# A change to a kernel

A Trainium2 kernel in Tile for eight cores. Each change is traced through the code before it is run; then its result is given, and at the end why.

## The reference

~~~python
import numpy as np
import jax
import jax.numpy as jnp
def _softmax(x, axis=-1):
    return jax.nn.softmax(x, axis=axis)
def _gelu(x):
    return jax.nn.gelu(x, approximate=True)
def _silu(x):
    return jax.nn.silu(x)
def _sigmoid(x):
    return jax.nn.sigmoid(x)
def _layernorm(x, axis=-1, eps=1e-05):
    m = jnp.mean(x, axis=axis, keepdims=True)
    v = jnp.var(x, axis=axis, keepdims=True)
    return (x - m) / jnp.sqrt(v + eps)
def _scatter_add(tgt, idx, src, axis=0):
    return tgt.at[idx].add(src)
def _segment_sum(src, seg, n):
    return jax.ops.segment_sum(src, seg, n)
kernel_name = 'mk_adaln_d1_jaxref_r4_cf851a'
def setup_float32(seed: int=0):
    np.random.seed(seed)
    _w = jnp.asarray
    def _L0_attn_setup():
        import jax, jax.numpy as jnp
        import numpy as np
        B, SQ, H = (2, 512, 512)
        NH = 16
        HN = H // NH
        key = jax.random.key(0)
        ks = jax.random.split(key, 6)
        query = jax.random.normal(ks[0], (B, SQ, H), dtype=jnp.float32)
        k_in = jax.random.normal(ks[1], (B, SQ, H), dtype=jnp.float32)
        v_in = jax.random.normal(ks[2], (B, SQ, H), dtype=jnp.float32)
        Wqkv = jax.random.normal(ks[3], (3 * H, H), dtype=jnp.float32) * (1.0 / np.sqrt(H))
        Wproj = jax.random.normal(ks[4], (H, H), dtype=jnp.float32) * (1.0 / np.sqrt(H))
        bproj = jnp.zeros((H,), dtype=jnp.float32)
        return {'query': query, 'key': k_in, 'value': v_in, 'Wqkv': Wqkv, 'Wproj': Wproj, 'bproj': bproj}
    _L0_attn_in = _L0_attn_setup()
    def _L0_ffn_setup():
        import jax, jax.numpy as jnp
        import numpy as np
        B, S, D, H = (4, 512, 512, 2048)
        def fwht(x):
            orig_shape = x.shape
            n = orig_shape[-1]
            x = x.reshape(-1, n)
            h = 1
            while h < n:
                xb = x.reshape(-1, n // (2 * h), 2, h)
                a = xb[:, :, 0, :]
                b = xb[:, :, 1, :]
                x = jnp.stack([a + b, a - b], axis=2).reshape(-1, n)
                h *= 2
            scale = jnp.asarray(1.0 / np.sqrt(n), dtype=x.dtype)
            return (x * scale).reshape(orig_shape)
        key = jax.random.key(0)
        kx, k1, k2, k3 = jax.random.split(key, 4)
        x = jax.random.normal(kx, (B, S, D), dtype=jnp.float32)
        W1 = jax.random.normal(k1, (H, D), dtype=jnp.float32) * (1.0 / np.sqrt(D))
        W2 = jax.random.normal(k2, (D, H), dtype=jnp.float32) * (1.0 / np.sqrt(H))
        W3 = jax.random.normal(k3, (H, D), dtype=jnp.float32) * (1.0 / np.sqrt(D))
        return {'x': x, 'W1': W1, 'W2': W2, 'W3': W3}
    _L0_ffn_in = _L0_ffn_setup()
    _L0_c = _w((lambda *s: np.random.randn(*s).astype(np.float32) * 0.05)(2, 512))
    _L0_wmod = _w((lambda *s: np.random.randn(*s).astype(np.float32) * 0.05)(512, 6 * 512) * 512 ** (-0.5))
    _d = {'L0_attn_query': _L0_attn_in['query'], 'L0_attn_key': _L0_attn_in['key'], 'L0_attn_value': _L0_attn_in['value'], 'L0_attn_Wqkv': _L0_attn_in['Wqkv'], 'L0_attn_Wproj': _L0_attn_in['Wproj'], 'L0_attn_bproj': _L0_attn_in['bproj'], 'L0_ffn_W1': _L0_ffn_in['W1'], 'L0_ffn_W2': _L0_ffn_in['W2'], 'L0_ffn_W3': _L0_ffn_in['W3'], 'L0_c': _L0_c, 'L0_wmod': _L0_wmod}
    _x0 = _d['L0_attn_query']
    _d['L0_attn_query'] = jax.random.normal(jax.random.fold_in(jax.random.key(0), 1), (2, 2048, 512), dtype=_x0.dtype)
    del _x0
    return _d
def reference_float32(L0_attn_query, L0_attn_key, L0_attn_value, L0_attn_Wqkv, L0_attn_Wproj, L0_attn_bproj, L0_ffn_W1, L0_ffn_W2, L0_ffn_W3, L0_c, L0_wmod):
    def _L0_attn_ref(query, key, value, Wqkv, Wproj, bproj):
        import jax, jax.numpy as jnp
        import numpy as np
        B, SQ, H = (2, 512, 512)
        NH = 16
        HN = H // NH
        b, sq, h = query.shape
        nh, hn = (NH, HN)
        norm = 1.0 / jnp.sqrt(jnp.asarray(hn, query.dtype))
        x = jnp.transpose(query, (1, 0, 2)).reshape(sq * b, h)
        mixed = x @ Wqkv.T
        mixed = mixed.reshape(sq, b, nh, 3, hn)
        q = mixed[..., 0, :]
        k = mixed[..., 1, :]
        v = mixed[..., 2, :]
        q = q.reshape(sq, b * nh, hn).transpose(1, 0, 2)
        k = k.reshape(sq, b * nh, hn).transpose(1, 0, 2)
        v = v.reshape(sq, b * nh, hn).transpose(1, 0, 2)
        attn = jnp.einsum('gqd,gkd->gqk', q, k) * norm
        attn = jax.nn.softmax(attn, axis=-1)
        ctx = jnp.einsum('gqk,gkd->gqd', attn, v)
        ctx = ctx.reshape(nh, b, sq, hn)
        ctx = jnp.transpose(ctx, (2, 1, 0, 3)).reshape(sq * b, h)
        out = ctx @ Wproj.T + bproj
        out = out.reshape(sq, b, h)
        return jnp.transpose(out, (1, 0, 2))
    def _L0_ffn_ref(x, W1, W2, W3):
        import jax, jax.numpy as jnp
        import numpy as np
        B, S, D, H = (4, 512, 512, 2048)
        def fwht(x):
            orig_shape = x.shape
            n = orig_shape[-1]
            x = x.reshape(-1, n)
            h = 1
            while h < n:
                xb = x.reshape(-1, n // (2 * h), 2, h)
                a = xb[:, :, 0, :]
                b = xb[:, :, 1, :]
                x = jnp.stack([a + b, a - b], axis=2).reshape(-1, n)
                h *= 2
            scale = jnp.asarray(1.0 / np.sqrt(n), dtype=x.dtype)
            return (x * scale).reshape(orig_shape)
        up_gate = jnp.einsum('bsd,hd->bsh', x, W1)
        up_lin = jnp.einsum('bsd,hd->bsh', x, W3)
        hidden = jax.nn.silu(up_gate) * up_lin
        hidden = fwht(hidden)
        out = jnp.einsum('bsh,dh->bsd', hidden, W2)
        return out
    x = L0_attn_query
    mod = (_silu(L0_c) @ L0_wmod).reshape(L0_c.shape[0], 6, 1, -1)
    sa, ca, ga, sb, cb, gb = (mod[:, 0], mod[:, 1], mod[:, 2], mod[:, 3], mod[:, 4], mod[:, 5])
    ga = (2 * (ga >= 0) - 1) * jnp.maximum(jnp.abs(ga), 0.25)
    gb = (2 * (gb >= 0) - 1) * jnp.maximum(jnp.abs(gb), 0.25)
    h = _layernorm(x, axis=-1) * (1 + ca) + sa
    x = x + ga * _L0_attn_ref(h, L0_attn_key, L0_attn_value, L0_attn_Wqkv, L0_attn_Wproj, L0_attn_bproj)
    h = _layernorm(x, axis=-1) * (1 + cb) + sb
    x = x + gb * _L0_ffn_ref(h, L0_ffn_W1, L0_ffn_W2, L0_ffn_W3)
    return x
_drawn_inputs = setup_float32
def setup_float32(seed=0):
    import zlib
    import numpy as np
    out = dict(_drawn_inputs(seed))
    spreads = {'L0_attn_bproj': (0.0, 1.191)}
    factors = {'L0_attn_Wqkv': 3.951, 'L0_attn_Wproj': 3.93}
    for name, (base, spread) in spreads.items():
        noise = np.random.default_rng([zlib.crc32(name.encode()), seed]).standard_normal(out[name].shape)
        drawn = base * np.exp(spread * noise) if base else spread * noise
        out[name] = jnp.asarray(drawn.astype(out[name].dtype))
    for name, factor in factors.items():
        out[name] = (out[name] * factor).astype(out[name].dtype)
    return out
def setup_inputs():
    return {k: jnp.asarray(v).astype(jnp.bfloat16) for k, v in setup_float32(0).items()}
def reference(**inputs):
    out = reference_float32(**{k: v.astype(jnp.float32) for k, v in inputs.items()})
    return jax.tree.map(lambda v: v.astype(jnp.bfloat16), out)
~~~

## The kernel

This version passes the check below. Parts that the changes do not touch are left out, as marked.

~~~python
import contextlib
import numpy as np
import ml_dtypes
import concourse.bass as bass
import concourse.tile as tile
from concourse import mybir
BF = mybir.dt.bfloat16
F32 = mybir.dt.float32
AF = mybir.ActivationFunctionType
ALU = mybir.AluOpType
ET = mybir.EngineType
GROUPS = [list(range(8))]
NORM = 1.0 / float(np.sqrt(32.0))
SHIFT = 62.0
EPS = 1e-5
PIECES = [(0, 64), (512, 64), (1024, 64), (1536, 64)]
PIECE_OF = [0, 0, 1, 1, 2, 2, 3, 3]
LAST_QC = (1, 3, 5, 7)
def input_shard_spec():
    eight = ("core_a", "core_b", "hbm")
    return {
        "L0_ffn_W1": (eight, None),
        "L0_ffn_W3": (eight, None),
        "L0_ffn_W2": (eight, None),
        "L0_attn_Wproj": (eight, None),
    }
def _hadamard(n):
    h = np.ones((1, 1), np.float32)
    while h.shape[0] < n:
        h = np.block([[h, h], [h, -h]])
    return h
def kernel(tc, ins, outs):
# ... lines 33 to 45 left out
    with contextlib.ExitStack() as st:
        const = st.enter_context(tc.sbuf_pool(name="const", bufs=1))
        work = st.enter_context(tc.sbuf_pool(name="work", bufs=2))
        ppool = st.enter_context(tc.sbuf_pool(name="ppool", bufs=2))
        psum = st.enter_context(tc.psum_pool(name="psum", bufs=1))
        pv = {}
        spool = [None, None]
        rot = [["MA", "MB"], 0]
        held = [None]
        def open_phase(name, banks):
            if spool[0] is not None:
                spool[1].close()
            spool[1] = contextlib.ExitStack()
            spool[0] = spool[1].enter_context(tc.psum_pool(name=name, bufs=1))
            rot[0] = banks
            rot[1] = 0
        slow = {}
        last = [None]
        now = [0]
        pending = {}
        def mtile(shape, dtype, name):
            banks = rot[0]
            order = [banks[(rot[1] + i) % len(banks)] for i in range(len(banks))]
            order = [t for t in order if t != held[0]]
            tag = next((t for t in order if slow.get(t, 0) <= now[0]), order[0])
            rot[1] = banks.index(tag) + 1
            last[0] = tag
            slow.pop(tag, None)
            if tag in pending:
                pending.pop(tag)()
            return (psum if tag == "MA" else spool[0]).tile(shape, dtype, name=name, tag=tag)
        def hold():
            held[0] = last[0]
        def release():
            held[0] = None
        st.callback(lambda: spool[1].close())
        open_phase("psA", ["MA", "MC"])
        xb = [const.tile([128, 8, 512], BF, name=f"xb{i}", tag="og", bufs=2) for i in range(2)]
        wm = [const.tile([128, 4, 512], BF, name=f"wm{i}", tag="fw", bufs=2) for i in range(2)]
        wmr = const.tile([128, 4, 256], BF, name="wmr")
        call = const.tile([12, 128], BF, name="call")
        ident = const.tile([128, 128], BF, name="ident")
        had = const.tile([128, 128], BF, name="had")
        bp = const.tile([1, 512], BF, name="bp")
        xr = const.tile([128, 4, 512], BF, name="xr")
        def load_x(eng, n0, n):
            eng.dma_start(
                out=xb[n0 // 8][:, n0 % 8 : n0 % 8 + n, :],
                in_=xf[bass.ds(b_own * 2048 + 128 * n0, 128 * n), :].rearrange("(n p) d -> p n d", p=128),
            )
# ... lines 96 to 104 left out
        WT = const.tile([128, 4, 4, 96], BF, name="WT")
# ... lines 106 to 111 left out
        mhalf = const.tile([128, 4], F32, name="mhalf")
        nc.vector.memset(mhalf[:], -0.5)
        Vaug = const.tile([128, 16, 4, 33], BF, name="Vaug")
        nc.vector.memset(Vaug[:, :, :, 32:33], 1.0)
        ones = const.tile([1, 128], BF, name="ones")
        nc.vector.memset(ones[:], 1.0)
        warm = const.tile([128, 512], BF, name="warm")
        nc.vector.memset(warm[:], 0.0)
        hT = const.tile([128, 4, 2048], BF, name="hT")
        mv = const.tile([128, 16, 2], F32, name="mv")
        KT = const.tile([128, 2048], BF, name="KT")
        QT = const.tile([128, 2048], BF, name="QT")
        WR = const.tile([128, 4, 3, 128], BF, name="WR")
        sT = const.tile([128, 12], BF, name="sT")
        msc = const.tile([128, 8], F32, name="msc")
        def pe_warm(n):
            wt = psum.tile([128, 512], F32, name="wt", tag="PV")
            for _ in range(n):
                nc.tensor.matmul(wt[:], warm[:, 0:128], warm[:], start=True, stop=True)
        xns = {}
        def ln_chunk(j):
            xc = xb[j // 2][:, 4 * (j % 2) : 4 * (j % 2) + 4, :]
            xn = work.tile([128, 4, 512], BF, name="xn")
            stt = work.tile([128, 4, 6], F32, name="stt")
            ve = work.tile([128, 4], F32, name="ve")
            rs = work.tile([128, 4], F32, name="rs")
# ... lines 138 to 152 left out
        def h_chunk(j, engs):
            xn = xns.pop(j)
            for c2 in range(2):
                T = mtile([128, 2, 512], BF, "T")
# ... lines 157 to 178 left out
        def mod_own():
            th = const.tile([12, 128], F32, name="th")
            nc.scalar.activation(out=th[:], in_=call[:], func=AF.Tanh, scale=0.5)
            sl = const.tile([12, 128], F32, name="sl")
            slb = const.tile([12, 128], BF, name="slb")
# ... lines 184 to 202 left out
        def reorder_w():
            for t, eng in ((1, nc.scalar), (0, nc.gpsimd), (2, nc.scalar)):
                o = WR[:, :, t, :].rearrange("p c (i d) -> p c i d", i=4)
                i = WT[:, :, :, 32 * t : 32 * t + 32]
                if eng is nc.scalar:
                    eng.copy(o, i)
                else:
                    eng.tensor_copy(o, i)
        W13s = const.tile([128, 2, 4, 256], BF, name="W13s")
        W2s = const.tile([128, 16, 64], BF, name="W2s")
        Wps = const.tile([128, 4, 64], BF, name="Wps")
        W13 = const.tile([128, 8, 2, 4, 256], BF, name="W13")
        W2g = const.tile([128, 8, 16, 64], BF, name="W2g")
        PM = const.tile([128, 8, 512], BF, name="PM")
        pms = const.tile([128, 512], BF, name="pms")
        ga = const.tile([128, 512], F32, name="ga")
        gb = const.tile([128, 512], F32, name="gb")
        cb1 = const.tile([128, 512], F32, name="cb1")
        sb = const.tile([128, 512], F32, name="sb")
        def broadcast(dst, src, pattern="R p f -> S p R f", stream=None):
            with tc.collective(replica_groups=GROUPS, shared_outs=[dst], sems=1, stream=stream) as cc:
                inc = cc.remote_dma_broadcast_einops(dst, src, remote_sem=cc.sems[0], repeat=pattern)
                cc.wait_inc(cc.sems[0], inc, acquire=[dst])
        def weights_load():
            nc.sync.dma_start_transpose(out=W2s[:], in_=ins["L0_ffn_W2"][:, :])
            nc.sync.dma_start_transpose(out=Wps[:], in_=ins["L0_attn_Wproj"][:, :])
            nc.sync.dma_start_transpose(out=W13s[:, 0], in_=ins["L0_ffn_W1"][:, :])
            nc.sync.dma_start_transpose(out=W13s[:, 1], in_=ins["L0_ffn_W3"][:, :])
            nc.sync.dma_start(out=had[:], in_=had_d[:, :])
            nc.sync.dma_start(
                out=wmr[:], in_=wmod[:, bass.ds(pid * 256 + 1024, 256)].rearrange("(k p) n -> p k n", p=128)
            )
            nc.sync.dma_start(out=bp[:], in_=ins["L0_attn_bproj"][:].unsqueeze(0))
            for p, (q0, T) in enumerate(PIECES):
                for b in range(2):
                    nc.sync.dma_start(out=xr[64 * b : 64 * b + T, p, :], in_=x[b, bass.ds(pid * T + q0, T), :])
        W2h = const.tile([128, 16, 64], BF, name="W2h")
        had16 = [None]
        def weights_gp():
            srep = const.tile([128, 4, 2, 64], BF, name="srep")
            cur = W2s
            for s in range(4):
                h = 1 << s
                nxt = const.tile([128, 16, 64], BF if s == 3 else F32, name=f"fw{s}", tag="fw", bufs=2)
                cv = cur[:].rearrange("p (a two h) d -> p a two h d", two=2, h=h)
                nv = nxt[:].rearrange("p (a two h) d -> p a two h d", two=2, h=h)
                nc.gpsimd.tensor_tensor(nv[:, :, 0], cv[:, :, 0], cv[:, :, 1], ALU.add)
                yield
                nc.gpsimd.tensor_tensor(nv[:, :, 1], cv[:, :, 0], cv[:, :, 1], ALU.subtract)
                yield
                cur = nxt
            had16[0] = (srep, cur)
            for k in range(4):
                nc.gpsimd.tensor_copy(srep[:, k, 0, :], sT[:, 4 + k : 5 + k].to_broadcast([128, 64]))
                nc.gpsimd.tensor_copy(srep[:, k, 1, :], sT[:, 8 + k : 9 + k].to_broadcast([128, 64]))
            nc.gpsimd.tensor_copy(pms[:, 0:256], Wps[:].rearrange("p a b -> p (a b)"))
            yield
        def weights_w13():
            broadcast(
                W13[:].rearrange("p r a b c -> p r (a b c)"), W13s[:].rearrange("p a b c -> p (a b c)")
            )
        def weights_pe():
            srep, cur = had16[0]
            ps_r = mtile([128, 256], F32, "ps_r")
            for k in range(4):
                nc.tensor.matmul(ps_r[:], srep[:, k, :, :], wmr[:, k, :], start=(k == 0), stop=(k == 3))
            nc.vector.tensor_copy(pms[:, 256:512], ps_r[:])
            yield ("c", 1024)
            for hh in range(2):
                ps_h = mtile([128, 8, 64], F32, "ps_h")
                nc.tensor.matmul(ps_h[:], had[:], cur[:, 8 * hh : 8 * hh + 8, :], start=True, stop=True)
                nc.vector.tensor_copy(W2h[:, 8 * hh : 8 * hh + 8, :], ps_h[:])
                yield ("c", 512)
            broadcast(PM[:], pms[:])
            broadcast(W2g[:].rearrange("p r a b -> p r (a b)"), W2h[:].rearrange("p a b -> p (a b)"))
        def weights_post():
            mods = PM[:, :, 256:512].rearrange("p (m h) f -> p m h f", h=2)
            def guard(dst, m):
                sg = work.tile([128, 512], F32, name="sg", tag="tA")
                d = dst[:].rearrange("p (h f) -> p h f", h=2)
                s_ = sg[:].rearrange("p (h f) -> p h f", h=2)
                nc.vector.tensor_scalar(s_, mods[:, m], 0.0, 0.5, op0=ALU.is_ge, op1=ALU.subtract)
                nc.vector.scalar_tensor_tensor(d, mods[:, m], -1.0, mods[:, m], op0=ALU.mult, op1=ALU.max)
                nc.vector.scalar_tensor_tensor(d, d, 0.25, s_, op0=ALU.max, op1=ALU.mult)
            guard(ga, 0)
            guard(gb, 3)
            nc.gpsimd.tensor_copy(sb[:].rearrange("p (h f) -> p h f", h=2), mods[:, 1])
            nc.gpsimd.tensor_scalar(
                cb1[:].rearrange("p (h f) -> p h f", h=2), mods[:, 2], 1.0, None, op0=ALU.add
            )
        def proj_t(t, j, dst):
            for ch in range(4):
                nc.tensor.matmul(
                    dst, WR[:, ch, t, :], hT[:, ch, 512 * j : 512 * j + 512], start=(ch == 0), stop=(ch == 3)
                )
        def k_chunk(j, dst, eng=None):
            proj_t(1, j, dst)
            if eng == "a":
                nc.scalar.copy(KT[:, 512 * j : 512 * j + 512], dst)
            else:
                nc.vector.tensor_copy(KT[:, 512 * j : 512 * j + 512], dst)
        def q_chunk(j, dst, eng=None):
            proj_t(0, j, dst)
            nc.vector.tensor_copy(QT[:, 512 * j : 512 * j + 512], dst)
        def v_chunk(j, dst, eng=None):
            for t in range(4):
                n = 4 * j + t
                for ch in range(4):
                    nc.tensor.matmul(
                        dst[:, 128 * t : 128 * t + 128],
                        hT[:, ch, 128 * n : 128 * n + 128],
                        WR[:, ch, 2, :],
                        start=(ch == 0),
                        stop=(ch == 3),
                    )
            o = Vaug[:, 4 * j : 4 * j + 4, :, 0:32]
            i = dst.rearrange("p (t h d) -> p t h d", t=4, h=4)
            if eng == "a":
                nc.scalar.copy(o, i)
            else:
                nc.vector.tensor_copy(o, i)
        hid = const.tile([128, 16, 128], BF, name="hid")
# ... lines 325 to 328 left out
        NA = 32
        NG = len(units) // 2
        groups = [units[2 * i : 2 * i + 2] for i in range(NG)]
        rstat = const.tile([128, 2, 8], F32, name="rstat")
        nc.vector.memset(rstat[:], 1.0)
        send = [const.tile([128, 8, 64], BF, name=f"send{J}") for J in range(4)]
        recv = [const.tile([128, 8, 64], BF, name=f"recv{J}") for J in range(4)]
        P_tiles = {}
        fillers = []
        urgent = []
        events = []
        S_tiles = {}
        def emit_qk(gs, nbuf):
            for g in gs:
                S_tiles[g] = spool[0].tile([128, 2, 512], F32, name="S", tag=f"S{g % nbuf}")
            for kk in range(2):
                for g in gs:
                    for u, (qc, ktp, h) in enumerate(groups[g]):
                        kt = 2 * ktp + kk
                        nc.tensor.matmul(
                            S_tiles[g][:, u, 256 * kk : 256 * kk + 256],
                            KT[32 * h : 32 * h + 32, 128 * kt : 128 * kt + 128],
                            QT[32 * h : 32 * h + 32, 256 * qc : 256 * qc + 256],
                            start=True,
                            stop=True,
                        )
        def emit_exp(g):
            P = ppool.tile([128, 2, 512], BF, name="P", bufs=5)
            nc.scalar.activation(out=P[:], in_=S_tiles.pop(g)[:], func=AF.Exp, scale=NORM, bias=-SHIFT)
            P_tiles[g] = P
        def emit_pv(g):
            P = P_tiles.pop(g)
            for u, (qc, ktp, h) in enumerate(groups[g]):
                if ktp == 0 and h == 0:
                    pool, tag = (spool[0], "MB") if qc == 1 else (psum, "PV")
                    pv[qc] = pool.tile([128, 2, 4, 33], F32, name="PV", tag=tag)
                for kk in range(2):
                    for qb in range(2):
                        kt = 2 * ktp + kk
                        nc.tensor.matmul(
                            pv[qc][:, qb, h, :],
                            P[:, u, 256 * kk + 128 * qb : 256 * kk + 128 * qb + 128],
                            Vaug[:, kt, h, :],
                            start=(kt == 0 and h == 0 and qb == 0),
                            stop=(kt == 15 and h == 3 and qb == 1),
                            skip_group_check=True,
                        )
                if ktp == 7 and h == 3:
                    finish_pv(qc)
                    events.append((NA if qc == 1 else now[0] + 1, finish_qc, qc))
                    if qc in LAST_QC:
                        events.append((now[0] + 6, start_ffn, PIECE_OF[qc]))
                    if qc in (2, 4):
                        urgent.append(q_filler(qc // 2 + 1))
        def start_ffn(p):
            urgent.append(ffn_a(p))
            fillers.append(ffn_b(p, now[0] + 6))
        norm_ctx = {}
        bad = const.tile([128, 16], BF, name="bad")
        bads = const.tile([128, 8, 16], BF, name="bads")
        flag = const.tile([1, 1], mybir.dt.int32, name="flag")
        def guard_send():
            nc.vector.tensor_scalar(bad[:, 0:8], rstat[:, 0, :], 1e30, None, op0=ALU.is_gt)
            nc.vector.tensor_scalar(bad[:, 8:16], rstat[:, 1, :], 1e-30, None, op0=ALU.is_lt)
            broadcast(bads[:], bad[:], stream="bad")
        def guard_flag():
            pb = mtile([1, 128], F32, "pb")
            nc.tensor.matmul(
                pb[:], Vaug[:, 0, 0, 32:33], bads[:].rearrange("p r f -> p (r f)"), start=True, stop=True
            )
            fm = work.tile([1, 1], F32, name="fm", bufs=1)
            nc.vector.tensor_reduce(fm[:], pb[:], axis=mybir.AxisListType.X, op=ALU.max)
            nc.vector.tensor_scalar(flag[:], fm[:], 1.0, None, op0=ALU.min)
        def exact_attention(qt):
            ctx = work.tile([128, 4, 32], BF, name="ctxs", tag="ctx")
            for h in range(4):
                r = slice(32 * h, 32 * h + 32)
                S = spool[0].tile([128, 2048], F32, name="SS", tag="SS")
# ... lines 407 to 414 left out
                mx = work.tile([128, 1], F32, name="mx", bufs=1)
                nc.vector.tensor_reduce(mx[:], S[:], axis=mybir.AxisListType.X, op=ALU.max)
                nb = work.tile([128, 1], F32, name="nb", bufs=1)
                nc.vector.tensor_scalar(nb[:], mx[:], -NORM, None, op0=ALU.mult)
                P = const.tile([128, 2048], BF, name="Ps", tag="og", bufs=2)
                nc.scalar.activation(out=P[:], in_=S[:], func=AF.Exp, scale=NORM, bias=nb[:])
                PT = const.tile([128, 16, 128], BF, name="PTs", tag="og", bufs=2)
                for k2 in range(2):
                    tp = spool[0].tile([128, 8, 128], BF, name="tps", tag="TT")
                    for k in range(8):
                        kt = 8 * k2 + k
                        nc.tensor.transpose(tp[:, k, :], P[:, 128 * kt : 128 * kt + 128], ident[:])
                    nc.vector.tensor_copy(PT[:, 8 * k2 : 8 * k2 + 8, :], tp[:])
                p = psum.tile([128, 33], F32, name="pvs", tag="PV")
                for kt in range(16):
                    nc.tensor.matmul(p[:], PT[:, kt, :], Vaug[:, kt, h, :], start=(kt == 0), stop=(kt == 15))
                rl = work.tile([128, 1], F32, name="rls", bufs=1)
                nc.vector.reciprocal(rl[:], p[:, 32:33])
                nc.vector.tensor_scalar(ctx[:, h, :], p[:, 0:32], rl[:], None, op0=ALU.mult)
            pt = mtile([128, 128], BF, "pts")
            nc.tensor.transpose(pt[:], ctx[:].rearrange("p h d -> p (h d)"), ident[:])
            s0 = 2 * (qt % 4)
            nc.vector.tensor_copy(send[qt // 4][:, s0 : s0 + 2, :].rearrange("p s t -> p (s t)"), pt[:])
        def finish_pv(qc):
            p = pv.pop(qc)
            rl = work.tile([128, 8], F32, name="rl")
            nc.vector.reciprocal(rl[:], p[:, :, :, 32].rearrange("p a b -> p (a b)"))
            ctx = work.tile([128, 2, 4, 32], BF, name="ctx")
            nc.vector.tensor_tensor(
                ctx[:].rearrange("p a b d -> p (a b) d"),
                p[:, :, :, 0:32].rearrange("p a b d -> p (a b) d"),
                rl[:].unsqueeze(2).to_broadcast([128, 8, 32]),
                ALU.mult,
            )
            nc.vector.tensor_tensor(rstat[:, 0, :], rstat[:, 0, :], rl[:], ALU.max)
            nc.vector.tensor_tensor(rstat[:, 1, :], rstat[:, 1, :], rl[:], ALU.min)
            norm_ctx[qc] = ctx
        def finish_qc(qc):
            ctx = norm_ctx.pop(qc)
            pt = psum.tile([128, 256], BF, name="pt", tag="PV")
            for qb in range(2):
                nc.tensor.transpose(
                    pt[:, 128 * qb : 128 * qb + 128], ctx[:, qb].rearrange("p h d -> p (h d)"), ident[:]
                )
            p = PIECE_OF[qc]
            nc.vector.tensor_copy(
                send[p][:, 4 * (qc % 2) : 4 * (qc % 2) + 4, :].rearrange("p s t -> p (s t)"), pt[:]
            )
            if qc in LAST_QC:
                exchange(p)
        def exchange(p):
            with tc.collective(replica_groups=GROUPS, shared_outs=[recv[p][:]], sems=1) as cc:
                inc = cc.remote_dma_broadcast_einops(
                    recv[p][:], send[p][:], remote_sem=cc.sems[0], rearrange="R p S f -> S p R f"
                )
                cc.wait_inc(cc.sems[0], inc, acquire=[recv[p][:]])
        x2s, h2s, ready_at = {}, {}, {}
        sides = []
        posts = []
        direct = [False]
        def ffn_a(J):
            t0 = work.tile([128, 512], F32, name="t0", tag="tA")
            x2 = work.tile([128, 512], F32, name="x2", bufs=3)
            m0 = mtile([128, 512], F32, "m0")
            for ch in range(4):
                nc.tensor.matmul(
                    m0[:],
                    recv[J][:, 2 * ch : 2 * ch + 2, :],
                    PM[:, :, 64 * ch : 64 * ch + 64],
                    start=(ch == 0),
                    stop=False,
                )
            nc.tensor.matmul(m0[:], ones[:], bp[:], start=False, stop=True)
            nc.vector.tensor_tensor(t0[:], m0[:], ga[:], ALU.mult)
            yield ("c", 2560)
            sides.append(ln2(J, t0, x2))
        def ln2(J, t0, x2):
            nc.vector.scalar_tensor_tensor(x2[:], t0[:], 2.0, xr[:, J, :], op0=ALU.mult, op1=ALU.add)
            s6 = work.tile([128, 6], F32, name="s6")
            m2 = work.tile([128, 2], F32, name="m2")
            nc.vector.bn_stats(s6[:], x2[:])
            nc.vector.bn_aggr(m2[:], s6[:])
            v2 = work.tile([128, 1], F32, name="v2")
            r2 = work.tile([128, 1], F32, name="r2")
            nc.vector.tensor_scalar(v2[:], m2[:, 1:2], EPS, None, op0=ALU.add)
            nc.gpsimd.tensor_tensor(r2[:], v2[:], mhalf[:, 0:1], ALU.pow)
            yield
            t1 = work.tile([128, 512], F32, name="t1", tag="tA")
            h2 = work.tile([128, 512], BF, name="h2", bufs=3)
            nc.vector.scalar_tensor_tensor(t1[:], x2[:], m2[:, 0:1], cb1[:], op0=ALU.subtract, op1=ALU.mult)
            nc.vector.scalar_tensor_tensor(h2[:], t1[:], r2[:], sb[:], op0=ALU.mult, op1=ALU.add)
            x2s[J], h2s[J] = x2, h2
            ready_at[J] = now[0]
            yield
        def ffn_b(J, slot):
            yield ("until", slot)
            while not direct[0] and (J not in h2s or now[0] <= ready_at[J]):
                yield ("wait", 1)
            x2, h2 = x2s.pop(J), h2s.pop(J)
            T = 64
            mt = mtile([128, 4, 128], BF, "mt")
            for ch in range(4):
                nc.tensor.transpose(mt[:, ch, :], h2[:, 128 * ch : 128 * ch + 128], ident[:])
            h2T = work.tile([128, 4, 128], BF, name="h2T")
            nc.vector.tensor_copy(h2T[:], mt[:])
            yield ("wait", 1)
            for i in range(8):
                m = mtile([128, 2, 2, 128], F32, "mgu")
                hold()
                for w in range(2):
                    for q in range(2):
                        for ch in range(4):
                            nc.tensor.matmul(
                                m[:, w, q, :],
                                W13[:, i, w, ch, 128 * q : 128 * q + 128],
                                h2T[:, ch, :],
                                start=(ch == 0),
                                stop=(ch == 3),
                            )
                        if w + q < 2:
                            yield ("c", 512)
                release()
                tt = work.tile([128, 2, 128], F32, name="tt", bufs=2)
                uu = work.tile([128, 2, 128], F32, name="uu", bufs=2)
                gu = m
                if not direct[0]:
                    gu = work.tile([128, 2, 2, 128], F32, name="gu", bufs=2)
                    nc.vector.tensor_copy(gu[:], m[:])
                def post(gu=gu, tt=tt, uu=uu, i=i):
                    nc.scalar.activation(out=tt[:], in_=gu[:, 0], func=AF.Tanh, scale=0.5)
                    yield
                    nc.vector.scalar_tensor_tensor(uu[:], tt[:], 1.0, gu[:, 0], op0=ALU.add, op1=ALU.mult)
                    nc.vector.tensor_tensor(hid[:, 2 * i : 2 * i + 2, :], uu[:], gu[:, 1], ALU.mult)
                if direct[0]:
                    for _ in post():
                        pass
                else:
                    posts.append(post())
                yield ("c", 512)
            t2 = work.tile([128, 512], F32, name="t2", tag="tA")
            ob = work.tile([128, 512], BF, name="ob")
            nh = 2 if J == 3 else 1
            for hf in range(nh):
                W = 512 // nh
                sl = slice(W * hf, W * hf + W)
                mo = mtile([128, W], F32, "mo")
                hold()
                for o in range(16):
                    nc.tensor.matmul(
                        mo[:],
                        hid[:, o, :],
                        W2g[:, 8 // nh * hf : 8 // nh * (hf + 1), o, :],
                        start=(o == 0),
                        stop=(o == 15),
                    )
                    if o < 15:
                        yield ("c", W)
                release()
                nc.vector.tensor_tensor(t2[:, sl], mo[:], gb[:, sl], ALU.mult)
                nc.vector.scalar_tensor_tensor(
                    ob[:, sl], t2[:, sl], 1.0 / float(np.sqrt(2048.0)), x2[:, sl], op0=ALU.mult, op1=ALU.add
                )
                g_ = const.tile([128, 8, W], BF, name="og", tag="og", bufs=2)
                broadcast(g_[:], ob[:, sl], stream=f"out{hf}")
                q0 = PIECES[J][0]
                for b in range(2):
                    (nc.sync if b == 0 or J < 3 else nc.scalar).dma_start(
                        out=out[b, q0 : q0 + 512, sl].rearrange("(R t) d -> t R d", R=8),
                        in_=g_[64 * b : 64 * b + 64, :, :],
                    )
                yield ("c", W)
        def chunk(j):
            yield from h_chunk(j, "vvvv")
            yield ("wait", 1)
            dst = mtile([128, 512], F32, "mk")
            k_chunk(j, dst[:])
            yield ("c", 2048)
            dst = mtile([128, 512], F32, "mv")
            v_chunk(j, dst[:])
            yield ("c", 2048)
        def q_filler(j):
            q_chunk(j, mtile([128, 512], F32, "mq")[:])
            yield ("c", 2048)
        with tc.manual_schedule(engines={ET.PE, ET.Activation, ET.DVE, ET.Pool}):
            credit = [0]
            blocked = [0]
            def drain(gen):
                for _ in gen:
                    pass
            def dummy(cols):
                w_ = mtile([128, 512], F32, "wd")
                while cols > 0:
                    nc.tensor.matmul(w_[:], warm[:, 0:128], warm[:], start=True, stop=True)
                    cols -= 512
            def advance(gens):
                for sd in list(gens):
                    if next(sd, 1) is not None:
                        gens.remove(sd)
            def fill(slot, budget, floor=0, mid=None):
                got = -credit[0]
                if mid is None:
                    advance(sides)
                while got < budget:
                    if mid is not None and got >= budget // 2:
                        mid()
                        mid = None
                        advance(sides)
                    queue = urgent if urgent and held[0] is None else fillers
                    if not queue or (queue is fillers and slot < blocked[0]):
                        break
                    try:
                        kind, v = next(queue[0])
                    except StopIteration:
                        queue.pop(0)
                        continue
                    if kind == "wait":
                        blocked[0] = slot + v
                    elif kind == "until":
                        blocked[0] = v
                    else:
                        got += v
                if mid is not None:
                    mid()
                    advance(sides)
                credit[0] = min(0, budget - got)
                if got + 256 <= floor and held[0] is None:
                    dummy(floor - got)
            def run_events():
                for e in sorted([e for e in events if e[0] <= now[0]], key=lambda e: e[0]):
                    events.remove(e)
                    e[1](e[2])
            def weave(gen, other):
                for v in gen:
                    for o in other:
                        next(o, None)
                    yield v
                drain(other[0])
            mo_ = mod_own()
# ... lines 653 to 663 left out
            l1 = ln_chunk(1)
            for i, _ in enumerate(h_chunk(0, "avav")):
                if i % 2:
                    pe_warm(3 * i - 1)
                    next(l1, None)
                    next(l1, None)
            S0 = spool[0].tile([128, 2, 512], F32, name="S0", tag="S0")
            S1 = spool[0].tile([128, 2, 512], F32, name="S1", tag="S1")
            k_chunk(0, mtile([128, 512], F32, "mk")[:], "a")
            q_chunk(0, S0[:, 0, :])
            v_chunk(0, S1[:, 0, :], "a")
            weights_load()
            drain(l1)
            wg = weights_gp()
            cur = None
            for g in range(NA + 2):
                now[0] = g
                if g < NA and g % 8 == 0:
                    for f in fillers:
                        drain(f)
                    fillers.clear()
                    j = g // 8 + 1
                    if j < 3:
                        fillers.append(weave(chunk(j), [ln_chunk(j + 1), wg]))
                    elif j == 3:
                        drain(wg)
                        weights_w13()
                        fillers.append(chunk(j))
                    else:
                        fillers.append(weights_pe())
                        fillers.append(q_filler(1))
                if g < NA:
                    emit_qk([g], 2)
                    emit_exp(g)
                if g >= 2:
                    emit_pv(g - 2)
                if g < NA:
                    run_events()
                if 2 <= g < NA:
                    fill(g, 1000)
            for f in fillers:
                drain(f)
            fillers.clear()
            open_phase("psB", ["MA"])
            for g in range(NA, NG + 2, 2):
                now[0] = g
                if g == NA + 4:
                    weights_post()
                if g < NG:
                    emit_qk([g, g + 1], 3)
                    emit_exp(g)
                    ready = list(posts)
                    advance(ready)
                    emit_exp(g + 1)
                    fill(g, 2048, 1024, run_events)
                    for po in ready:
                        drain(po)
                        posts.remove(po)
                if g > NA:
                    emit_pv(g - 2)
                    emit_pv(g - 1)
            for po in posts:
                drain(po)
            posts.clear()
            direct[0] = True
            open_phase("psC", ["MA", "X0", "X1", "X2", "X3", "X4", "X5"])
            assert [e[1] for e in sorted(events, key=lambda e: e[0])] == [finish_qc, start_ffn]
            finish_qc(7)
            guard_send()
            rest = urgent + fillers
            work_left = (v for f in rest for v in f)
            def run_left(cols):
                got = 0
                for kind, v in work_left:
                    now[0] += 3
                    got += v if kind == "c" else 0
                    if got > cols:
                        break
            for sd in sides:
# ... lines 743 to 752 left out
            for i, (kind, v) in enumerate(fin):
                now[0] += 3
                if kind == "wait":
                    dummy(512 * 2)
                if i == 12:
                    guard_flag()
        spool[1].close()
        spool[0] = None
        unsafe = nc.values_load(flag[0:1, 0:1], min_val=0, max_val=1)
        with tc.If(unsafe == 1):
# ... lines 763 to 778 left out
~~~

## The check

Each version is built for the chip and then run in the instruction-level simulator with its race detector on. The run must end, and the outputs must be finite and agree with the reference within bounds. A version can fail by a data race, a semaphore race, a deadlock, NaN or inf, wrong values, a read of memory that it has not written, or a refusal by the build. The simulator fills memory that was never written with NaN and refuses most reads of bytes that still belong to an earlier tile. Tile gives a tile its slot at its first write; tiles of one tag take their slots in the order in which the code first writes them, while other ready work may be reordered; a deadlock over slots is found when the kernel is built.

## Change 1, to the kernel above

~~~diff
--- before.py
+++ after.py
@@ -79,6 +79,10 @@
         def release():
             held[0] = None
         st.callback(lambda: spool[1].close())
+        score = contextlib.ExitStack()
+        st.callback(score.close)
+        spsum = score.enter_context(tc.psum_pool(name="psS", bufs=1))
+        Sq = [spsum.tile([128, 2, 512], F32, name=f"Sq{i}", tag=f"S{i}") for i in range(2)]
         open_phase("psA", ["MA", "MC"])
         xb = [const.tile([128, 8, 512], BF, name=f"xb{i}", tag="og", bufs=2) for i in range(2)]
         wm = [const.tile([128, 4, 512], BF, name=f"wm{i}", tag="fw", bufs=2) for i in range(2)]
@@ -295,6 +299,15 @@
                 nc.tensor.matmul(
                     dst, WR[:, ch, t, :], hT[:, ch, 512 * j : 512 * j + 512], start=(ch == 0), stop=(ch == 3)
                 )
+        def proj_steps(t, j, dst):
+            hold()
+            for ch in range(4):
+                nc.tensor.matmul(
+                    dst, WR[:, ch, t, :], hT[:, ch, 512 * j : 512 * j + 512], start=(ch == 0), stop=(ch == 3)
+                )
+                if ch < 3:
+                    yield ("c", 512)
+            release()
         def k_chunk(j, dst, eng=None):
             proj_t(1, j, dst)
             if eng == "a":
@@ -340,7 +353,8 @@
         S_tiles = {}
         def emit_qk(gs, nbuf):
             for g in gs:
-                S_tiles[g] = spool[0].tile([128, 2, 512], F32, name="S", tag=f"S{g % nbuf}")
+                i = (g - (NA if nbuf == 3 else 0)) % nbuf
+                S_tiles[g] = (spsum if i < 2 else spool[0]).tile([128, 2, 512], F32, name="S", tag=f"S{i}")
             for kk in range(2):
                 for g in gs:
                     for u, (qc, ktp, h) in enumerate(groups[g]):
@@ -468,6 +482,11 @@
                     recv[p][:], send[p][:], remote_sem=cc.sems[0], rearrange="R p S f -> S p R f"
                 )
                 cc.wait_inc(cc.sems[0], inc, acquire=[recv[p][:]])
+        def dummy(cols):
+            w_ = mtile([128, 512], F32, "wd")
+            while cols > 0:
+                nc.tensor.matmul(w_[:], warm[:, 0:128], warm[:], start=True, stop=True)
+                cols -= 512
         x2s, h2s, ready_at = {}, {}, {}
         sides = []
         posts = []
@@ -484,9 +503,13 @@
                     start=(ch == 0),
                     stop=False,
                 )
+                if ch == 0:
+                    hold()
+                yield ("c", 512)
+            release()
             nc.tensor.matmul(m0[:], ones[:], bp[:], start=False, stop=True)
             nc.vector.tensor_tensor(t0[:], m0[:], ga[:], ALU.mult)
-            yield ("c", 2560)
+            yield ("c", 512)
             sides.append(ln2(J, t0, x2))
         def ln2(J, t0, x2):
             nc.vector.scalar_tensor_tensor(x2[:], t0[:], 2.0, xr[:, J, :], op0=ALU.mult, op1=ALU.add)
@@ -508,16 +531,20 @@
             yield
         def ffn_b(J, slot):
             yield ("until", slot)
-            while not direct[0] and (J not in h2s or now[0] <= ready_at[J]):
+            while not direct[0] and (J not in h2s or now[0] <= ready_at[J] + 2):
                 yield ("wait", 1)
             x2, h2 = x2s.pop(J), h2s.pop(J)
-            T = 64
+            if not direct[0]:
+                dummy(1024)
+                yield ("c", 1024)
             mt = mtile([128, 4, 128], BF, "mt")
             for ch in range(4):
                 nc.tensor.transpose(mt[:, ch, :], h2[:, 128 * ch : 128 * ch + 128], ident[:])
             h2T = work.tile([128, 4, 128], BF, name="h2T")
             nc.vector.tensor_copy(h2T[:], mt[:])
+            yield ("c", 512)
             yield ("wait", 1)
+            gu = None
             for i in range(8):
                 m = mtile([128, 2, 2, 128], F32, "mgu")
                 hold()
@@ -534,17 +561,25 @@
                         if w + q < 2:
                             yield ("c", 512)
                 release()
-                tt = work.tile([128, 2, 128], F32, name="tt", bufs=2)
-                uu = work.tile([128, 2, 128], F32, name="uu", bufs=2)
-                gu = m
-                if not direct[0]:
-                    gu = work.tile([128, 2, 2, 128], F32, name="gu", bufs=2)
-                    nc.vector.tensor_copy(gu[:], m[:])
-                def post(gu=gu, tt=tt, uu=uu, i=i):
-                    nc.scalar.activation(out=tt[:], in_=gu[:, 0], func=AF.Tanh, scale=0.5)
+                if direct[0] and gu is None:
+                    n, gate, up = 2, m[:, 0], m[:, 1]
+                else:
+                    if gu is None:
+                        gu = work.tile([128, 2, 4, 128], F32, name="gu", bufs=2)
+                    lo = 2 * (i % 2)
+                    nc.vector.tensor_copy(gu[:, :, lo : lo + 2, :], m[:])
+                    if i % 2 == 0 and i < 7:
+                        yield ("c", 512)
+                        continue
+                    n, gate, up = 4, gu[:, 0], gu[:, 1]
+                    gu = None
+                def post(n=n, gate=gate, up=up, o=2 * i + 2 - n):
+                    tt = work.tile([128, 4, 128], F32, name="tt", bufs=1)
+                    uu = work.tile([128, 4, 128], F32, name="uu", bufs=1)
+                    nc.scalar.activation(out=tt[:, 0:n], in_=gate, func=AF.Tanh, scale=0.5)
                     yield
-                    nc.vector.scalar_tensor_tensor(uu[:], tt[:], 1.0, gu[:, 0], op0=ALU.add, op1=ALU.mult)
-                    nc.vector.tensor_tensor(hid[:, 2 * i : 2 * i + 2, :], uu[:], gu[:, 1], ALU.mult)
+                    nc.vector.scalar_tensor_tensor(uu[:, 0:n], tt[:, 0:n], 1.0, gate, op0=ALU.add, op1=ALU.mult)
+                    nc.vector.tensor_tensor(hid[:, o : o + n, :], uu[:, 0:n], up, ALU.mult)
                 if direct[0]:
                     for _ in post():
                         pass
@@ -593,19 +628,17 @@
             v_chunk(j, dst[:])
             yield ("c", 2048)
         def q_filler(j):
-            q_chunk(j, mtile([128, 512], F32, "mq")[:])
-            yield ("c", 2048)
+            dst = mtile([128, 512], F32, "mq")
+            yield from proj_steps(0, j, dst[:])
+            nc.vector.tensor_copy(QT[:, 512 * j : 512 * j + 512], dst[:])
+            yield ("c", 512)
         with tc.manual_schedule(engines={ET.PE, ET.Activation, ET.DVE, ET.Pool}):
             credit = [0]
             blocked = [0]
+            holder = [fillers]
             def drain(gen):
                 for _ in gen:
                     pass
-            def dummy(cols):
-                w_ = mtile([128, 512], F32, "wd")
-                while cols > 0:
-                    nc.tensor.matmul(w_[:], warm[:, 0:128], warm[:], start=True, stop=True)
-                    cols -= 512
             def advance(gens):
                 for sd in list(gens):
                     if next(sd, 1) is not None:
@@ -619,7 +652,8 @@
                         mid()
                         mid = None
                         advance(sides)
-                    queue = urgent if urgent and held[0] is None else fillers
+                    queue = holder[0] if held[0] is not None else (urgent or fillers)
+                    holder[0] = queue
                     if not queue or (queue is fillers and slot < blocked[0]):
                         break
                     try:
@@ -667,18 +701,16 @@
                     pe_warm(3 * i - 1)
                     next(l1, None)
                     next(l1, None)
-            S0 = spool[0].tile([128, 2, 512], F32, name="S0", tag="S0")
-            S1 = spool[0].tile([128, 2, 512], F32, name="S1", tag="S1")
             k_chunk(0, mtile([128, 512], F32, "mk")[:], "a")
-            q_chunk(0, S0[:, 0, :])
-            v_chunk(0, S1[:, 0, :], "a")
+            q_chunk(0, Sq[0][:, 0, :])
+            v_chunk(0, Sq[1][:, 0, :], "a")
             weights_load()
             drain(l1)
             wg = weights_gp()
             cur = None
-            for g in range(NA + 2):
+            for g in range(NA):
                 now[0] = g
-                if g < NA and g % 8 == 0:
+                if g % 8 == 0:
                     for f in fillers:
                         drain(f)
                     fillers.clear()
@@ -692,25 +724,28 @@
                     else:
                         fillers.append(weights_pe())
                         fillers.append(q_filler(1))
-                if g < NA:
-                    emit_qk([g], 2)
-                    emit_exp(g)
+                emit_qk([g], 2)
+                emit_exp(g)
                 if g >= 2:
                     emit_pv(g - 2)
-                if g < NA:
-                    run_events()
-                if 2 <= g < NA:
+                run_events()
+                if g >= 2:
                     fill(g, 1000)
             for f in fillers:
                 drain(f)
             fillers.clear()
+            for g in (NA, NA + 1):
+                now[0] = g
+                emit_qk([g], 3)
+                emit_pv(g - 2)
             open_phase("psB", ["MA"])
             for g in range(NA, NG + 2, 2):
                 now[0] = g
                 if g == NA + 4:
                     weights_post()
                 if g < NG:
-                    emit_qk([g, g + 1], 3)
+                    if g > NA:
+                        emit_qk([g, g + 1], 3)
                     emit_exp(g)
                     ready = list(posts)
                     advance(ready)
@@ -726,6 +761,9 @@
                 drain(po)
             posts.clear()
             direct[0] = True
+            spool[1].close()
+            spool[0] = None
+            score.close()
             open_phase("psC", ["MA", "X0", "X1", "X2", "X3", "X4", "X5"])
             assert [e[1] for e in sorted(events, key=lambda e: e[0])] == [finish_qc, start_ffn]
             finish_qc(7)
~~~

### Trace

1. Diff in order.
 - New pool `psS` with `Sq[0]`, `Sq[1]`, tags S0/S1, 4 KiB per partition each.
 - `proj_steps`: `proj_t` with yields inside a hold.
 - `emit_qk`: index `i`; S0/S1 from `spsum`, S2 from `spool[0]`.
 - `dummy` moves up.
 - `ffn_a` holds `m0` and yields per `ch`.
 - `ffn_b`: longer wait, `dummy(1024)`, `gu` doubled and filled by pairs, `tt`/`uu` in `post` with `bufs=1`.
 - `q_filler` uses `proj_steps`.
 - `fill` gets `holder`.
 - The start uses `Sq`; the loop ends at NA; groups 32 and 33 get their QK before psB opens.
 - `score.close()` before psC.

2. Do the PSUM banks fit? `psum` has MA and PV, 2 banks; `spsum` has S0 and S1, 4 banks. psA shows MC and MB, 2 banks: 8. psB shows S2, 2 banks: 8. psC has X0 to X5 and opens after `score.close()`: 2 + 6 = 8. Bank tags used in the left-out lines of `h_chunk` and `mod_own` are not visible. The printed sum is exactly full in each phase.

3. Are pools closed in stack order? `psS` opens before psA. psA closes inside `open_phase("psB")`; at the end `spool[1].close()` comes before `score.close()`, and `spool[0] = None` prevents a second close in `open_phase`. The later `st.callback(score.close)` meets an empty stack. Closed.

4. S slots across the switch. Phase A: group 30 in S0, 31 in S1, both with `emit_exp` issued. In `for g in (NA, NA + 1)`, group 32 has i = 0, group 33 has i = 1, so QK 32 waits for exp 30 and QK 33 for exp 31. Neither lies in psA, so closing psA leaves them alone. At g = 32 the QK is skipped by `if g > NA`, and exp 32 and 33 pop their tiles. At g = 34, i = 2 and 0: S2 is new, S0 follows exp 32. At g = 126, i = 94 % 3 = 1 and 127 gives 2; their exps come in the same trip. Every overwritten tile has its reader issued earlier.

5. Do groups 32 and 33 find Q? Fillers are drained first, including `q_filler(1)`, which writes QT columns 512 to 1023. `emit_pv(30)` and `emit_pv(31)` run before `open_phase("psB")`, so `finish_pv(1)` reads the MB tile before psA closes. `now` is 32 and 33 there as before, so event times do not move.

6. Can a hold break `mtile`? In psB the only bank is MA; a call while MA is held leaves `order` empty, and `order[0]` raises at build. Calls in psB: `ffn_a`, `ffn_b`, `q_filler`, `dummy`.
 Inside `fill`, `queue = holder[0] if held[0] is not None` keeps the generator that holds at the head, since `start_ffn` and `urgent.append` only append. The trailing `dummy` tests `held[0] is None`. The `dummy(1024)` in `ffn_b` runs before its own hold, and fillers are reached only when unheld or themselves holding. `mid` calls `finish_qc`, which takes PV, and `start_ffn`, which builds generators. `ln2`, posts and `weights_post` take no bank.
 Can `blocked` stall a held filler? "wait" and "until" are yielded outside holds. Closed.

7. Accumulation through yields. `m0` starts at ch = 0, then `hold()` records `last[0]`, its own tag; nothing calls `mtile` between. Matmuls interleaved at the yields go to S and PV banks. The Trainium skill says `first_mm` clears only the bank × quadrants its own matmul writes, so the partial sum in MA survives. `proj_steps` follows the same pattern, and `q_filler` copies `dst` after ch = 3.

8. Pairing in `ffn_b`. i = 0: `gu` allocated, columns 0:2 copied, continue. i = 1: columns 2:4, n = 4, o = 4 - 4 = 0, `hid[:, 0:4]`. i = 2, 3: o = 4. i = 7: o = 12, `hid[:, 12:16]`. Turning direct at even i gives n = 2, o = 2i. Turning direct at odd i finds `gu` not None and finishes the pair with n = 4. `gate` and `uu[:, 0:n]` agree: [128, 4, 128] or [128, 2, 128]. All 16 rows are written once.

9. Can `bufs=1` for `tt` deadlock? `advance(ready)` emits Tanh; a second Tanh in that call would need the first `tt` read by a later DVE instruction. A pair costs 4096 columns and a fill has 2048, so at most one post becomes ready per trip, and `drain(po)` emits its DVE reads in the same trip. Even with two, that DVE read depends on the first Tanh only, not on the second. `gu` with two slots: the third pair starts after the first pair's post was drained. The remainder is drained before direct.

10. Space. `gu` grows from 2 × 2048 to 2 × 4096; `tt` and `uu` stay at 2048 each. Const tiles printed sum to 159200 bytes (W13 32768; og, hT and W2g 16384 each; fw, PM, the four modulation tiles, and send with recv, 8192 each; the rest smaller). ppool: 10240. work: xn 8192, tA 4096, x2 6144, h2 3072, h2T 2048, tt and uu 4096, gu 8192, ob 2048, ctx 1024, small ones about 770: about 39680. Total about 209120 against about 208 KiB, the usable figure the Trainium skill gives. About 3.6 KiB is left; any tile in left-out lines would eat into that. The printed lines fit.

11. Timing. `ffn_b` waits for `ready_at[J] + 2`; `ln2` is advanced each fill, so the wait ends. One piece costs about 1024 + 512 + 16384 + 8192 in `ffn_b` and 2560 in `ffn_a`, plus at most 2048 for a Q chunk, about 30700. A piece lasts 32 groups, 16 fills of 2048 = 32768. `q_filler(2)` is queued when qc 2 ends, 16 groups before qc 4 needs QT, and urgent goes first.

12. The tail. `held` is one variable. If left-out lines between `run_left` and `fin` interleave `ffn_a(3)` with a held `ffn_b(2)`, one release drops the other's protection; rotation over seven banks would have to come round to the unfinished tile to make a slot cycle. Those lines are not shown, so this stays open. `dummy` in `fin` is defined earlier now. The removed `T` has no printed reader in `ffn_b`.

13. Weighing. The riskiest new access is group 32 and 33's QK across the pool switch; `(spsum if i < 2 else spool[0])` keeps it in a live pool, and the exps of 30 and 31 precede it. The single-bank hold is closed by `holder`. What remains is unseen: space in left-out lines, then a slot deadlock in the tail. The forecast is a pass.

Verdict before the run: it passes the check (chance of passing: 73 in 100).

### Result

The version passed the check.

## Why change 1 passed

A near version gave wrong values:

~~~text
AssertionError: relative error 2.010005e-02 > 2e-2
assert 0.020100048151559555 < 0.02
~~~

From that version to this one:

~~~diff
--- before.py
+++ after.py
@@ -562,5 +562,5 @@
                             yield ("c", 512)
                 release()
-                if direct[0]:
+                if direct[0] and gu is None:
                     n, gate, up = 2, m[:, 0], m[:, 1]
                 else:
~~~

The easiest place to break is the change of mode inside `ffn_b`. Gate and up columns now go into `gu` in pairs: an even `i` copies its half and does `continue`, leaving the activation to the following odd `i`. `direct[0] = True` can arrive between the two, while the generator is suspended and `gu` holds a half that no `post` has taken; draining `posts` cannot reach it.

The line that keeps this right is `if direct[0] and gu is None:`. At odd `i` with a half pending, the else branch copies the second half, takes `n = 4`, and `o=2 * i + 2 - n` covers both halves.

The near version has only `if direct[0]:`. There the odd `i` takes `n = 2` from `m` and the even half is dropped, so `hid[:, 2 * i - 2 : 2 * i, :]` keeps the previous piece's values, which the `mo` matmuls then read. These were written and are finite, so neither NaN nor an unwritten read appears. The message fits: relative error 2.010005e-02 against 2e-2, with that condition the only difference. The piece hit is likely 2; the message does not name it. The deciding rule comes from the code: every row of `hid` must be rewritten for each piece.

On a chip. No chip run of this version is shown, and a pass in the simulator leaves that open.

The trace in hindsight. The forecast was right. Step 8 decided it: "Turning direct at odd i finds `gu` not None and finishes the pair with n = 4", and the near version fails without exactly that. The last step nevertheless ranked the QK of groups 32 and 33 as riskiest, and did not name this switch. The space sum of step 10 recounts to about 209120 bytes of about 208 KiB. Steps 2, 10 and 12 left doubts on lines left out: banks, space, and held tiles in the tail. The pass settles all three for the build and the simulator.

To carry over. When a generator begins to gather work over two trips and a flag outside it can change the path between them, check that the trip after the flag flips still finishes the half already stored.
